# A change to a kernel

A Trainium2 kernel in raw Bass. Each change is traced through the code before it is run; then its result is given, and at the end why.

## The inputs

From the reference program:

~~~python
kernel_name = 'mk_xattn_seq_d1_seqx_r4_17b4b7'
_drawn_inputs = setup_inputs
def setup_inputs(seed: int=0):
    np.random.seed(seed)
    _w = jnp.asarray
    def _rec_inputs():
        import jax
        import jax.numpy as jnp
        _rk = jax.random.key(seed)
        x = -0.000719 + 1.001 * jax.random.normal(jax.random.fold_in(_rk, 1), (8, 512, 320), jnp.float32)
        _lenS = 512 - jax.random.randint(jax.random.fold_in(_rk, 7), (8,), 0, max(1, 512 // 4) + 1, jnp.int32)
        _lenS2 = 512 - jax.random.randint(jax.random.fold_in(_rk, 8), (8,), 0, max(1, 512 // 4) + 1, jnp.int32)
        _ctx_2048P = jax.random.normal(jax.random.fold_in(_rk, 11), (8, 16, 512), jnp.float32)
        _ctx_2048c = jax.random.dirichlet(jax.random.fold_in(_rk, 511), 0.3 * jnp.ones((16,), jnp.float32), (8, 512))
        _ctx_2048t = jnp.einsum('bsk,bkd->bsd', _ctx_2048c, _ctx_2048P)
        _ctx_2048t = _ctx_2048t * jax.lax.rsqrt(jnp.mean(jnp.square(_ctx_2048t)) + 1e-12) * 0.953939
        ctx_2048 = 0.00257118 + 0.99863 * (_ctx_2048t + 0.3 * jax.random.normal(jax.random.fold_in(_rk, 611), (8, 512, 512), jnp.float32))
        fside_S_0 = jax.random.uniform(jax.random.fold_in(_rk, 12), (512,), jnp.float32, 0.0, 0.999706)
        return (x, ctx_2048, fside_S_0)
    x, ctx_2048, fside_S_0 = _rec_inputs()
    def _L0_xattn_setup():
        import jax, jax.numpy as jnp
        import numpy as np
        HEADS = 20
        NUM_TOKENS = 4
        IP_SCALE = 1.0
        SEM_SCALE = 0.5
        RESCALE = 1.0
        EPS = 1e-12
        def _l2norm(x, axis=-1):
            n = jnp.sqrt(jnp.sum(x * x, axis=axis, keepdims=True))
            return x / jnp.maximum(n, EPS)
        key = jax.random.key(seed)
        ks = jax.random.split(key, 10)
        B, S, C = (2, 256, 320)
        T, E = (81, 512)
        inp = {'hidden_states': jax.random.normal(ks[0], (B, S, C), jnp.float32), 'encoder_hidden_states': jax.random.normal(ks[1], (B, T, E), jnp.float32), 'spatial_mask': jax.random.uniform(ks[2], (S,), jnp.float32), 'W_q': jax.random.normal(ks[3], (C, C), jnp.float32) * C ** (-0.5), 'W_k': jax.random.normal(ks[4], (E, C), jnp.float32) * E ** (-0.5), 'W_v': jax.random.normal(ks[5], (E, C), jnp.float32) * E ** (-0.5), 'W_k_ip': jax.random.normal(ks[6], (E, C), jnp.float32) * E ** (-0.5), 'W_v_ip': jax.random.normal(ks[7], (E, C), jnp.float32) * E ** (-0.5), 'W_out': jax.random.normal(ks[8], (C, C), jnp.float32) * C ** (-0.5), 'b_out': jnp.zeros((C,), jnp.float32)}
        return inp
    _L0_xattn_all = _L0_xattn_setup()
    _L0_xattn_in = {k: v for k, v in _L0_xattn_all.items() if k in ('W_q', 'W_k', 'W_v', 'W_k_ip', 'W_v_ip', 'W_out', 'b_out')}
    del _L0_xattn_all
    return {'x': x, 'ctx_2048': ctx_2048, 'fside_S_0': fside_S_0, 'L0_xattn_W_q': _L0_xattn_in['W_q'], 'L0_xattn_W_k': _L0_xattn_in['W_k'], 'L0_xattn_W_v': _L0_xattn_in['W_v'], 'L0_xattn_W_k_ip': _L0_xattn_in['W_k_ip'], 'L0_xattn_W_v_ip': _L0_xattn_in['W_v_ip'], 'L0_xattn_W_out': _L0_xattn_in['W_out'], 'L0_xattn_b_out': _L0_xattn_in['b_out']}
def setup_inputs(seed=0):
    import zlib
    import numpy as np
    out = dict(_drawn_inputs(seed))
    spreads = {'L0_xattn_b_out': (0.0, 0.1)}
    factors = {}
    for name, (base, spread) in spreads.items():
        noise = np.random.default_rng([zlib.crc32(name.encode()), seed]).standard_normal(out[name].shape)
        drawn = base * np.exp(spread * noise) if base else spread * noise
        out[name] = jnp.asarray(drawn.astype(out[name].dtype))
    for name, factor in factors.items():
        out[name] = (out[name] * factor).astype(out[name].dtype)
    return out
~~~

## The kernel

This version passes the check below. Parts that the changes do not touch are left out, as marked.

~~~python
import concourse.bass as bass
from concourse import mybir
from contextlib import ExitStack
def xattn_kernel(
    nc: bass.Bass,
    x: bass.AP,
    ctx: bass.AP,
    spatial_mask: bass.AP,
    w_q: bass.AP,
    w_k: bass.AP,
    w_v: bass.AP,
    w_k_ip: bass.AP,
    w_v_ip: bass.AP,
    w_out: bass.AP,
    b_out: bass.AP,
    out: bass.AP,
):
    fp32 = mybir.dt.float32
    fp16 = mybir.dt.float16
    bf16 = mybir.dt.bfloat16
    ALU = mybir.AluOpType
    ACT = mybir.ActivationFunctionType
    AX = mybir.AxisListType
    B, S, C = x.shape
    E = ctx.shape[2]
    N_IP = 4
    T = ctx.shape[1] - N_IP
    H = 20
    D = C // H
    SCALE = float(D) ** -0.5
    SEM_SCALE = 0.5
    EPS = 1e-12
    TINY = 1e-30
    P = 128
    ST = S // P
    TT = 4
    TP = T // TT
    ET = E // P
    CT = [(c, min(P, C - c)) for c in range(0, C, P)]
    NC = len(CT)
    HIP = H * N_IP
    ALLIP = B * N_IP
    PROB_SCALE = 2.0 ** 14
    GRAM_TOP = 2.0 ** 14
    VW_PART = D + N_IP
    VCOLS = 2 * VW_PART + 1
    RCOLS = VW_PART + 1
    U_COLS = [T - TP * k for k in range(TT)]
    GH = [T * k for k in range(TT)]
    UL = [T * TT + sum(U_COLS[:k]) for k in range(TT)]
    U_ALL = T * TT + sum(U_COLS)
    PAIRS = [(0, 0), (1, 0), (2, 0), (0, 1), (1, 1), (0, 2)]
    KS = len(PAIRS) * D
    HEADS = B * H
    UNITS = HEADS * ST
    GROUP = 5
    ROUND = 2 * GROUP * ST
    ROUNDS = UNITS // ROUND
    LEAD = 6
    PROB_RING, FLAT_RING, TURNED_RING = 10, 4, 8
    POOL_LO = (1, 4, 6)
    q_parts = nc.dram_tensor("q_parts", [B, 3, D, H, S], bf16).ap()
    k_parts = nc.dram_tensor("k_parts", [B, 3, D, H, T], bf16).ap()
    v_parts = nc.dram_tensor("v_parts", [B, H, P, TT * VCOLS], fp16).ap()
    u_parts = nc.dram_tensor("u_parts", [B, P, U_ALL], fp16).ap()
    stack = ExitStack()
    with stack:
        def sb(name, shape, dt):
            return stack.enter_context(nc.sbuf_tensor(name, shape, dt))
        def sem(name):
            return stack.enter_context(nc.semaphore(name))
        ident = sb("ident", [P, P], fp32)
        ident16 = sb("ident16", [P, P], fp16)
        ones_row = sb("ones_row", [1, P], fp32)
        headmask = sb("headmask", [P, NC, H], fp32)
        spreadmask = sb("spreadmask", [P, NC, H], fp32)
        mask_col = sb("mask_col", [P, ST], fp32)
        wq = sb("wq", [P, 2, NC, C], fp16)
        wkv = sb("wkv", [P, 2 * ET * (2 * C + N_IP)], fp16)
        wk = wkv[:, 0:2 * ET * C].rearrange("p (a e c) -> p a e c", a=2, e=ET)
        wvx = wkv[:, 2 * ET * C:].rearrange("p (a e c) -> p a e c", a=2, e=ET)
        wout = sb("wout", [P, NC, C], fp32)
        kip_bd = sb("kip_bd", [P, NC, B, HIP], fp32)
        ip_scores = sb("ip_scores", [P, B, H, ST, N_IP], fp32)
        vip = sb("vip", [P, NC, ALLIP], fp32)
        vw = sb("vw", [96, B, C], fp32)
        scale = sb("scale", [P, 4], fp32)
        kept_scale = sb("kept_scale", [P, B, 2], fp32)
        reduced = sb("reduced", [P, HEADS, ST, RCOLS], fp32)
        norms = sb("norms", [P, UNITS], fp32)
        x_sb = sb("x_sb", [P, 2, ST, C], fp32)
        u_sb = sb("u_sb", [P, 2, U_ALL], fp16)
        v_ring = sb("v_ring", [P, 2, GROUP, TT, VCOLS], fp16)
        probs = sb("probs", [P, PROB_RING, T], fp32)
        neg_max = sb("neg_max", [P, 4], fp32)
        exp_bias = sb("exp_bias", [P, 4], fp32)
        discard = sb("discard", [P, 2, E], fp32)
        out_raw = sb("out_raw", [P, 4, 2, VCOLS], fp32)
        v_sb = sb("v_sb", [P, H, TT, VCOLS], fp16)
        work = sb("work", [P, 2 * NC * S], fp32)
        late = sb("late", [P, 2 * NC * 3 * S // 2], fp32)
# ... lines 102 to 122 left out
        def carve(parts_n, n):
            a = spare[0:parts_n, taken[0]:taken[0] + n]
            taken[0] += n
            assert taken[0] <= HEADS * ST * RCOLS
            return a
        ctx_sb = carve(P, TT * E).rearrange("p (k e) -> p k e", k=TT)
        ctx_t = carve(P, ET * T).bitcast(fp16).rearrange("p (a e t) -> p a e t", a=2, e=ET)
        x_t = carve(P, NC * S).bitcast(fp16).rearrange("p (a c s) -> p a c s", a=2, c=NC)
        wv_raw = carve(P, ET * C).rearrange("p (e c) -> p e c", e=ET)
        ipn_t = carve(P, ET * ALLIP).bitcast(fp16).rearrange("p (a e i) -> p a e i", a=2, e=ET)
        wk_ip = carve(P, ET * C).rearrange("p (e c) -> p e c", e=ET)
        wv_ip = carve(P, ET * C).rearrange("p (e c) -> p e c", e=ET)
        kip_batch = carve(P, NC * HIP).rearrange("p (m c) -> p m c", m=NC)
        ip_rows = carve(ALLIP, 2 * E).rearrange("p (a e) -> p a e", a=2)
        ip_t = carve(P, ET * ALLIP).rearrange("p (e i) -> p e i", e=ET)
        over_probs = probs[:, :, :].rearrange("p s t -> p (s t)")
        wk_raw = over_probs[:, 0:ET * C].rearrange("p (e c) -> p e c", e=ET)
        wq_raw = over_probs[:, ET * C:(ET + NC) * C].rearrange("p (m c) -> p m c", m=NC)
        w_squares = [late[:, n * ET * C:(n + 1) * ET * C].rearrange("p (e c) -> p e c", c=C) for n in range(3)]
        ip_squares = late[0:ALLIP, 3 * ET * C:3 * ET * C + E]
        NS, U = 2 * ST * C, H * ST
        text = late[:, 0:NS].rearrange("p (a s c) -> p a s c", a=2, s=ST)
        square, root = (late[:, NS + n * UNITS:NS + (n + 1) * UNITS] for n in range(2))
        inv_sum = late[:, NS + 2 * UNITS:NS + 2 * UNITS + 2 * U].rearrange("p (a u) -> p a u", a=2)
        vip_bd = kip_bd
        text_t = work[:, :].rearrange("p (a c s) -> p a c s", a=2, c=NC)
        fused, ip_exp = (over_probs[:, n * ST * HIP:(n + 1) * ST * HIP] for n in range(2))
        norm_tmp = [over_probs[:, 2 * ST * HIP + n * U:2 * ST * HIP + (n + 1) * U] for n in range(7)]
        ip_stat3 = sb("ip_stat3", [P, 2 * ST * H], fp32)
        ip_probs_t = sb("ip_probs_t", [96, 2, S], fp32)
        over_u = u_sb[:, :, :].rearrange("p a c -> p (a c)").bitcast(fp32)
        y_sb = over_u[:, 0:ST * C].rearrange("p (s c) -> p s c", s=ST)
        ip_probs = over_u[:, ST * C:ST * C + 2 * ST * HIP].rearrange("p (a s c) -> p a s c", a=2, s=ST)
        bank = [stack.enter_context(nc.psum_tensor(f"bank{j}", [P, 512], fp32)) for j in range(8)]
        def bank16(j):
            return bank[j][:, :].bitcast(fp16)
        GT_COL = [0, 0, P, 3 * P]
        S_BANK, Y_BANK, O_BANK = 0, 4, 6
        S_BANKS = 4
        consts_made = sem("consts_made")
        unwatched = sem("unwatched")
        ip_loaded = sem("ip_loaded")
        ip_weights_loaded = sem("ip_weights_loaded")
        wq_loaded = sem("wq_loaded")
        wq_padded = sem("wq_padded")
        wk_loaded = sem("wk_loaded")
        wv_loaded = sem("wv_loaded")
        wout_loaded = sem("wout_loaded")
        w_sums_ready = sem("w_sums_ready")
        w_top_ready = sem("w_top_ready")
        w_root_ready = sem("w_root_ready")
        w_row_ready = sem("w_row_ready")
        w_hi_split = sem("w_hi_split")
        w_split = sem("w_split")
        top_ready = sem("top_ready")
        top_root_ready = sem("top_root_ready")
        in_hi_split = sem("in_hi_split")
        ipn_hi_split = sem("ipn_hi_split")
        ip_cols_ready = sem("ip_cols_ready")
        kip_ready = sem("kip_ready")
        vip_bd_ready = sem("vip_bd_ready")
        vw_filled = sem("vw_filled")
        vw_ready = sem("vw_ready")
        late_loaded = sem("late_loaded")
        ip_step = sem("ip_step")
        ip_root = sem("ip_root")
        bank_filled = [sem(f"bank_filled{j}") for j in range(8)]
        bank_drained = [sem(f"bank_drained{j}") for j in range(8)]
        x_loaded = sem("x_loaded")
        ctx_loaded = sem("ctx_loaded")
        x_reloaded = [sem(f"x_reloaded{par}") for par in range(2)]
        sumsq_ready = sem("sumsq_ready")
# ... lines 195 to 219 left out
        weight_ready = sem("weight_ready")
        quad_filled = sem("quad_filled")
        unit_done = sem("unit_done")
        norms_done = sem("norms_done")
        out_drained = sem("out_drained")
        head_reduced = sem("head_reduced")
# ... lines 226 to 238 left out
        FIRST_USES = [0, 0, 0, 0, 0, 0, 0, 4]
        IP_USES, IP_AFTER = [1, 1, 1, 1, 0, 0, 0, 0], 2
        USES = [3, 3, 3, 3, 3, 3, 3, 4]
        R1 = 3
        Q_JOB = [(0, 2), (1, 2), (2, 2)]
        XT_JOB = [(0, 1), (1, 1), (2, 1)]
        CT_JOB = [(3, 1), (4, 1), (5, 1), (6, 1)]
        TOP_JOB, SCALE_JOB = (7, 2), (7, 3)
        W_TOP, TOP_0, W_SCALE, SCALE_0 = (7, -3), (7, -2), (7, -1), (7, 0)
        K_JOB = [(3, 2), (4, 2), (5, 2)]
        V_JOB = [(6, 2), (2, 3), (0, 3), (1, 3)]
        IPS_JOB = (7, 1)
        G_JOB, GT_JOB = [(4, 3), (5, 3), (6, 3), (7, 4)], (3, 3)
        def use(job, b):
            j, n = job
            if isinstance(b, int) and b == 0:
                return FIRST_USES[j] + n + (IP_USES[j] if n > IP_AFTER else 0)
            return FIRST_USES[j] + IP_USES[j] + USES[j] * b + n
        def ip_use(j):
            return FIRST_USES[j] + IP_AFTER + 1
        def end_of_phase1(j):
            return FIRST_USES[j] + IP_USES[j] + USES[j] * B
        CTX_COL, X_COL, Q_COL, K_COL = range(4)
        V_DOWN, SEM_DOWN = 2.0 ** -16, 2.0 ** -13
        IN_TOP = 2.0 ** 14
        GRAM_SCALE = GRAM_TOP / IN_TOP ** 2
        SEM_SCALED = IN_TOP * SEM_DOWN
        SQUARE_SCALE = SEM_SCALED ** 2 / GRAM_SCALE
        LOG_SCALE = 9.703125
        SPLIT = [(0, 0), (0, 1), (1, 0)]
        IN_TILES = NC + ET
        CONSTS = 13 + 1 + D
        def apart(eng):
            eng.sem_inc(unwatched, 1)
        def need(eng, signal, count):
            if not isinstance(count, int) or count > 0:
                eng.wait_ge(signal, count)
        def at(rnd, j):
            return rnd + j // ROUND, j % ROUND
        def by_pool(j):
            return j % 8 in POOL_LO
        POOL_LOS = [sum(by_pool(i) for i in range(j)) for j in range(ROUND + 1)]
        def lo_made(eng, rnd, j):
            rnd, j = at(rnd, j)
            if by_pool(j):
                need(eng, pool_lo_ready, POOL_LOS[ROUND] * rnd + POOL_LOS[j] + 1)
            else:
                need(eng, dve_lo_ready, (ROUND - POOL_LOS[ROUND]) * rnd + j - POOL_LOS[j] + 1)
        def landed(eng, rnd, j):
            rnd, j = at(rnd, j)
            need(eng, turned_landed[j % TURNED_RING], 16 * (ROUND // TURNED_RING * rnd + j // TURNED_RING + 1))
        def flat_rows(j):
            return flat[:, j % FLAT_RING]
        block = stack.enter_context(nc.Block())
        def load_group(eng, b, i, n):
            heads = bass.ds(i * GROUP, GROUP)
            for a0, copies in ((0, 3), (3, 2), (5, 1)):
                eng.dma_start(q_ring[a0 * D:(a0 + copies) * D, n], q_parts[b, 0:copies, :, heads, :].rearrange("a d h s -> (a d) h s"))\
                   .then_inc(group_loaded[n], 16)
            for part, (a0, copies) in enumerate(((0, 3), (3, 2), (5, 1))):
                eng.dma_start(k_ring[a0 * D:(a0 + copies) * D, n],
                              k_parts[b, part, :, heads, :].unsqueeze(0).broadcast_to([copies, D, GROUP, T]))\
                   .then_inc(group_loaded[n], 16)
        def load_values(eng, b, i, n):
            eng.dma_start(v_ring[:, n].rearrange("p h k c -> p h (k c)"),
                          v_parts[b, bass.ds(i * GROUP, GROUP), :, :].rearrange("h p c -> p h c")).then_inc(values_loaded[n], 16)
        @block.sync
        def _(sp):
            x_in = x.rearrange("b (s p) c -> b p s c", p=P)
            def load_ctx(b):
                for k in range(TT):
                    sp.dma_start(ctx_sb[:, k, :], ctx[b, k * TP:k * TP + P, :]).then_inc(ctx_loaded, 16)
# ... lines 311 to 329 left out
            def next_batch(b):
                sp.wait_ge(bank_filled[XT_JOB[-1][0]], use(XT_JOB[-1], b))
                sp.dma_start(x_sb[:, 0], x_in[b + 1]).then_inc(x_loaded, 16)
                sp.wait_ge(bank_filled[CT_JOB[-1][0]], use(CT_JOB[-1], b))
                load_ctx(b + 1)
                store_batch(b)
# ... lines 336 to 350 left out
            def turn(rnd, j):
                sp.wait_ge(hi_ready, ROUND * rnd + j + 1)
                apart(sp)
                lo_made(sp, rnd, j)
                apart(sp)
                need(sp, unit_done, ROUND * rnd + j + 1 - TURNED_RING)
                apart(sp)
                sp.dma_start_transpose(turned[:, j % TURNED_RING].rearrange("p a k s -> p (a k) s"),
                                       flat_rows(j).rearrange("p a k t -> p (a k t)")).then_inc(turned_landed[j % TURNED_RING], 16)
# ... lines 360 to 365 left out
            def load_x(b, par):
                sp.dma_start(x_sb[:, par], x_in[b]).then_inc(x_reloaded[par], 16)
            out_v = out.rearrange("b (s p) c -> b p s c", p=P)
            def store_y(b):
                for s in range(ST):
                    sp.wait_ge(y_ready, ST * b + s + 1)
                    sp.dma_start(out_v[b, :, s, :], y_sb[:, s, :]).then_inc(y_stored, 16)
# ... lines 373 to 382 left out
        def _(pool):
# ... lines 384 to 409 left out
            def block_diagonal(bd, src):
                for m, (c0, cn) in enumerate(CT):
                    tokens = src[0:cn, m, :].rearrange("p (b n) -> p b n", b=B)
                    last = nc.gpsimd.tensor_tensor(
                        bd[0:cn, m].rearrange("p b (h n) -> p b h n", n=N_IP), tokens.unsqueeze(2).broadcast_to([cn, B, H, N_IP]),
                        headmask[0:cn, m, :].unsqueeze(1).unsqueeze(3).broadcast_to([cn, B, H, N_IP]), ALU.mult)
                return last
# ... lines 417 to 429 left out
                    pool.wait_ge(bank_filled[IPS_JOB[0]], use(IPS_JOB, b - 1))
                apart(pool)
                for m, (c0, cn) in enumerate(CT):
                    last = nc.gpsimd.tensor_copy(kip_batch[0:cn, m, :], kip_bd[0:cn, m, b, :])
                last.then_inc(kip_ready, 1)
                pool.wait_ge(bank_drained[V_JOB[-1][0]], use(V_JOB[-1], b))
                apart(pool)
                for a in range(2):
                    nc.gpsimd.tensor_copy(v_sb[0:TP, :, :, a * VW_PART + D:(a + 1) * VW_PART],
                                          sem_parts[:, a].unsqueeze(1).broadcast_to([TP, H, TT, N_IP])).then_inc(sem_step, 1)
            batch(0, True)
            with pool.Fori(1, B) as b:
                batch(b, False)
            pool.wait_ge(kip_ready, B)
            block_diagonal(vip_bd, vip).then_inc(vip_bd_ready, 1)
            pool.wait_ge(scores_filled, 1)
            nc.gpsimd.memset(flat[:, :, :, :, TP:P], 0.0).then_inc(flat_padded, 1)
            def remainder(rnd, j):
                pool.wait_ge(hi_ready, ROUND * rnd + j + 1)
                rows = flat_rows(j)
                nc.gpsimd.tensor_tensor(rows[:, 1, :, 0:TP], probs[:, j % PROB_RING, :].rearrange("p (k t) -> p k t", k=TT),
                                        rows[:, 0, :, 0:TP], ALU.subtract).then_inc(pool_lo_ready, 1)
            def weigh(rnd, j):
                lo_made(pool, rnd, j)
                own = probs[:, at(rnd, j)[1] % PROB_RING, :].rearrange("p (k t) -> p k t", k=TT)
                nc.gpsimd.tensor_tensor(own, own, flat_rows(j)[:, 1, :, 0:TP], ALU.add).then_inc(weight_ready, 1)
            def reduce_head(g, slot):
                pool.wait_ge(out_drained, 2 * g + 2)
                apart(pool)
                raw = out_raw[:, 2 * slot:2 * slot + 2].rearrange("p a u c -> p (a u) c")
                nc.gpsimd.tensor_copy(reduced[:, g, :, VW_PART:RCOLS], raw[:, :, VCOLS - 1:VCOLS])
                nc.gpsimd.tensor_tensor(reduced[:, g, :, 0:VW_PART], raw[:, :, 0:VW_PART],
                                        raw[:, :, VW_PART:2 * VW_PART], ALU.add).then_inc(head_reduced, 1)
            REDUCE_AT = LEAD + 3 + ST - 1
            def units(rnd, first):
                for j in range(ROUND):
                    if by_pool(j):
                        remainder(rnd, j)
                    if not (first and j < 2):
                        weigh(rnd, j - 2)
                    if j % ST == REDUCE_AT % ST and not (first and j < REDUCE_AT):
                        reduce_head(ROUND // ST * rnd + (j - REDUCE_AT) // ST, (j - REDUCE_AT) // ST % 2)
            units(0, True)
            with pool.Fori(1, ROUNDS) as rnd:
                units(rnd, False)
            weigh(ROUNDS, -2)
            weigh(ROUNDS, -1)
            for g in range(HEADS - 1 - (REDUCE_AT - ST) // ST, HEADS):
                reduce_head(g, g % 2)
            pool.wait_ge(head_reduced, HEADS)
            def step(b, par, free):
                if free:
                    pool.wait_ge(text_t_filled, (NC + 1) * (b - 1))
                    apart(pool)
                    apart(pool)
                pool.wait_ge(inv_sum_ready, b + 1)
                apart(pool)
                red_b = reduced[:, bass.ds(b * H, H), :, 0:D]
                inv_b = inv_sum[:, par, :].rearrange("p (h s) -> p h s", s=ST)
                nc.gpsimd.tensor_tensor(text[:, par].rearrange("p s (h d) -> p h s d", d=D), red_b,
                                        inv_b.unsqueeze(3).broadcast_to([P, H, ST, D]), ALU.mult)\
                  .then_inc(text_ready, 1)
            step(0, 0, False)
            step(1, 1, False)
            with pool.Fori(1, B // 2) as pair:
                for par in range(2):
                    step(2 * pair + par, par, True)
        @block.scalar
        def _(act):
# ... lines 499 to 507 left out
            def scale_root(b):
                act.wait_ge(top_ready, b + 1)
                nc.scalar.activation(top[:, 1, :], top[:, 0, :], ACT.Sqrt, scale=IN_TOP ** -2).then_inc(top_root_ready, 1)
# ... lines 511 to 517 left out
            def weight_first(w, raw, n):
                nc.scalar.activation(w[:, 0, :, 0:C], raw, ACT.Identity, scale=w_scale[:, n:n + 1]).then_inc(w_hi_split, 1)
            weight_first(wq, wq_raw, 2)
            def ip_tokens():
                act.wait_ge(bank_filled[0], ip_use(0))
                nc.scalar.activation(ip_t, bank[0][:, 0:ET * ALLIP].rearrange("p (e i) -> p e i", e=ET), ACT.Copy)\
                  .then_inc(bank_drained[0], 1)
                act.wait_ge(bank_filled[1], ip_use(1))
                nc.scalar.activation(ipn_t[:, 0], bank[1][:, 0:ET * ALLIP].rearrange("p (e i) -> p e i", e=ET),
                                     ACT.Copy, scale=IN_TOP).then_inc(ipn_hi_split, 1)
                act.wait_ge(bank_drained[1], ip_use(1))
# ... lines 529 to 544 left out
                def ip_columns():
                    nc.scalar.activation(wvx[:, :, :, C:C + N_IP].rearrange("p a e c -> p (a e) c"),
                                         ipn_t[:, :, :, bass.ds(b * N_IP, N_IP)].rearrange("p a e c -> p (a e) c"), ACT.Copy)\
                      .then_inc(ip_cols_ready, 1)
                if not first:
                    ip_columns()
                def middle(t):
                    j, cn = (Q_JOB + K_JOB)[t], CT[t % NC][1]
                    n = S if t < NC else T
                    act.wait_ge(bank_drained[j[0]], use(j, b))
                    nc.scalar.activation(parts[0:cn, t, 1, 0:n], resid[0:cn, t % R1, 0:n], ACT.Copy).then_inc(mid_split, 1)
# ... lines 556 to 602 left out
                for k in range(1, TT):
                    src = bank16(GT_JOB[0])[0:TP, GT_COL[k]:GT_COL[k] + k * P].rearrange("p (i t) -> p i t", t=P)[:, :, 0:TP]
                    last_copy = nc.scalar.activation(u_sb[0:TP, 1, GH[k]:GH[k] + k * TP].rearrange("p (i t) -> p i t", t=TP), src, ACT.Copy)
                last_copy.then_inc(bank_drained[GT_JOB[0]], 1)
            batch(0, True, False)
            with act.Fori(1, B - 1) as b:
                batch(b, False, False)
            batch(B - 1, False, True)
            act.wait_ge(parts_saved, 1 + 16 * 2 * NC * B)
            act.wait_ge(v_saved, 1 + 16 * B)
            act.wait_ge(u_saved, 1 + 16 * B)
            def shift(rnd, j):
                rnd, j = at(rnd, j)
                act.wait_ge(row_max_found, ROUND * rnd + j + 1)
                nc.scalar.activation(exp_bias[:, j % 4:j % 4 + 1], neg_max[:, j % 4:j % 4 + 1], ACT.Copy, bias=LOG_SCALE)\
                  .then_inc(bias_ready, 1)
            def exp(rnd, j):
                act.wait_ge(bias_ready, ROUND * rnd + j + 1)
                need(act, norms_done, ROUND * rnd + j + 1 - PROB_RING)
                nc.scalar.activation(probs[:, j % PROB_RING, :], bank[S_BANK + j % S_BANKS][:, 0:T], ACT.Exp,
                                     bias=exp_bias[:, j % 4:j % 4 + 1]).then_inc(probs_ready, 1)
            def hi(rnd, j, first):
                act.wait_ge(probs_ready, ROUND * rnd + j + 1)
                if not (first and j < FLAT_RING):
                    landed(act, rnd, j - FLAT_RING)
                    need(act, weight_ready, ROUND * rnd + j + 1 - FLAT_RING)
                nc.scalar.activation(flat_rows(j)[:, 0, :, 0:TP], probs[:, j % PROB_RING, :].rearrange("p (k t) -> p k t", k=TT),
                                     ACT.Copy).then_inc(hi_ready, 1)
            def drain_out(g, pair, slot):
                act.wait_ge(unit_done, ST * g + 2 * pair + 2)
                need(act, head_reduced, g - 1)
                nc.scalar.activation(out_raw[:, 2 * slot + pair].rearrange("p u c -> p (u c)"),
                                     bank[O_BANK + pair][:, 0:2 * VCOLS], ACT.Copy).then_inc(out_drained, 1)
            DRAIN_AT = LEAD + 2
            LOAD_AT = 9
            def units(rnd, b, half, u_par, first, last):
                for j in range(ROUND):
                    if first and j == 0:
                        shift(0, 0)
                    exp(rnd, j)
                    if not (last and j == ROUND - 1):
                        shift(rnd, j + 1)
                    hi(rnd, j, first)
                    if j % 2 == (DRAIN_AT + 1) % 2 and not (first and j < DRAIN_AT + 1):
                        g, st = (j - DRAIN_AT) // ST, (j - DRAIN_AT) % ST
                        drain_out(ROUND // ST * rnd + g, st // 2, g % 2)
                    n = j // (ROUND // 2)
                    if j % (ROUND // 2) == LOAD_AT and not (first and n == 0) and not (last and n == 1):
                        free = 1 - n
                        act.wait_ge(scores_filled, ROUND * rnd + n * ROUND // 2)
                        act.wait_ge(unit_done, ROUND * rnd + n * ROUND // 2)
                        nb, i = (b, half * 2 + 1) if n == 0 else (b, 2) if half == 0 else (b + 1, 0)
                        load_group(act, nb, i, free)
                        load_values(act, nb, i, free)
                    if j == 15 and half == 0 and u_par is not None:
                        act.wait_ge(quad_filled, ROUND * rnd)
                        act.dma_start(u_sb[:, u_par, :], u_parts[b + 1]).then_inc(u_loaded, 16)
            units(0, 0, 0, None, True, False)
            units(1, 0, 1, None, False, False)
            with act.Fori(0, B // 2 - 1) as pair:
                for par in range(2):
                    for half in range(2):
                        units(4 * pair + 2 + 2 * par + half, 2 * pair + 1 + par, half, par, False, False)
            units(ROUNDS - 2, B - 1, 0, None, False, False)
            units(ROUNDS - 1, B - 1, 1, None, False, True)
            for u in range(UNITS - DRAIN_AT, UNITS):
                if u % 2 == 1:
                    drain_out(u // ST, u % ST // 2, u // ST % 2)
            act.wait_ge(square_ready, 1)
            nc.scalar.activation(root, square, ACT.Sqrt).then_inc(root_ready, 1)
            def ip_exps(b):
                act.wait_ge(ip_fused, b + 1)
                nc.scalar.activation(ip_exp, fused, ACT.Exp, scale=SEM_SCALE).then_inc(ip_exp_ready, 1)
            def step(b, par):
                for c, (c0, cn) in enumerate(CT):
                    act.wait_ge(text_t_filled, (NC + 1) * b + c + 1)
                    nc.scalar.activation(text_t[0:cn, par, c, :], bank[c][0:cn, 0:S], ACT.Copy).then_inc(text_t_ready, 1)
                act.wait_ge(text_t_filled, (NC + 1) * b + NC + 1)
                nc.scalar.activation(ip_probs_t[0:HIP, par, :], bank[NC][0:HIP, 0:S], ACT.Copy).then_inc(text_t_ready, 1)
# ... lines 682 to 693 left out
        def _(dve):
            def squares(b):
                for n_done, k in enumerate([*range(TT, TT + ST), *range(TT)]):
# ... lines 697 to 702 left out
                    a, n, pn = (ctx_sb[0:TP, k, :], E, TP) if k < TT else (x_sb[:, 0, k - TT, :], C, P)
                    nc.vector.scalar_tensor_tensor(discard[0:pn, k % 2, 0:n], a, 1.0, a, ALU.mult, ALU.mult,
                                                   accum_out=sumsq[0:pn, k:k + 1]).then_inc(sumsq_ready, 1)
                dve.wait_ge(sumsq_ready, (TT + ST) * (b + 1))
                nc.vector.tensor_reduce(row_max[0:TP, 0:1], sumsq[0:TP, 0:TT], AX.X, ALU.max)
                nc.vector.tensor_reduce(row_max[:, 1:2], sumsq[:, TT:TT + ST], AX.X, ALU.max).then_inc(row_max_ready, 1)
            def find_top(job, job_b, b):
                dve.wait_ge(bank_filled[job[0]], use(job, job_b))
                nc.vector.tensor_reduce(top[:, 0, :], bank[job[0]][0:1, 0:2 * P].rearrange("p (a t) -> p a t", a=2), AX.X, ALU.max)\
                  .then_inc(bank_drained[job[0]], 1)
                dve.wait_ge(bank_drained[job[0]], use(job, job_b))
                nc.vector.tensor_scalar(top[:, 0, :], top[:, 0, :], TINY, None, ALU.max).then_inc(top_ready, 1)
            def make_scales(b):
                dve.wait_ge(top_root_ready, b + 1)
                bound = top[:, 1, :]
                nc.vector.reciprocal(scale_row[:, CTX_COL:X_COL + 1], bound).then_inc(scale_row_ready, 1)
                nc.vector.tensor_scalar(scale_row[:, K_COL:K_COL + 2], w_top[:, 2, 0:2], bound[:, 0:1], None, ALU.mult)\
                  .then_inc(scale_row_ready, 1)
                nc.vector.tensor_scalar(scale_row[:, Q_COL:Q_COL + 1], w_top[:, 1, 2:3], bound[:, 1:2], None, ALU.mult)\
                  .then_inc(scale_row_ready, 1)
            def spread_scales(job, job_b, b):
                dve.wait_ge(bank_filled[job[0]], use(job, job_b))
                nc.vector.tensor_copy(kept_scale[:, b, 0:1], bank[job[0]][:, 4:5])
                nc.vector.tensor_copy(kept_scale[:, b, 1:2], bank[job[0]][:, CTX_COL:CTX_COL + 1])
                nc.vector.tensor_copy(scale[:, :], bank[job[0]][:, 0:4]).then_inc(bank_drained[job[0]], 1)
# ... lines 728 to 753 left out
            def weight_rest(w, raw, col, nth):
                dve.wait_ge(w_hi_split, nth)
                nc.vector.scalar_tensor_tensor(w[:, 1, :, 0:C], raw, w_scale[:, col:col + 1], w[:, 0, :, 0:C], ALU.mult,
                                               ALU.subtract).then_inc(w_split, 1)
# ... lines 758 to 803 left out
                def residual(t):
                    j, c0, cn = (Q_JOB + K_JOB)[t], *CT[t % NC]
                    n, col = (S, Q_COL) if t < NC else (T, K_COL)
                    dve.wait_ge(hi_split, 2 * NC * b + t + 1)
                    dve.wait_ge(parts_split, 2 * NC * b + t + 1)
                    nc.vector.scalar_tensor_tensor(resid[0:cn, t % R1, 0:n], bank[j[0]][0:cn, 0:n], scale[0:cn, col:col + 1],
                                                   parts[0:cn, t, 0, 0:n], ALU.mult, ALU.subtract)\
                      .then_inc(bank_drained[j[0]], 1)
# ... lines 812 to 828 left out
                def gram(k):
                    j, n = G_JOB[k], U_COLS[k]
                    full = bank[j[0]]
                    dve.wait_ge(gram_hi_split, TT * b + k + 1)
                    if n > TP:
                        dve.wait_ge(gram_hi2_split, (TT - 1) * b + k + 1)
                        nc.vector.scalar_tensor_tensor(u_sb[0:TP, 1, UL[k] + TP:UL[k] + n], full[0:TP, TP:n], 2.0 * GRAM_SCALE,
                                                       gram_hi2[:, k % 2, 0:n - TP], ALU.mult, ALU.subtract)
                    nc.vector.scalar_tensor_tensor(u_sb[0:TP, 1, UL[k]:UL[k] + TP], full[0:TP, 0:TP], GRAM_SCALE,
                                                   u_sb[0:TP, 1, GH[k] + k * TP:GH[k] + (k + 1) * TP],
                                                   ALU.mult, ALU.subtract).then_inc(bank_drained[j[0]], 1)
                if last:
                    dve.wait_ge(bank_filled[TOP_JOB[0]], use(TOP_JOB, b))
                    dve.sem_inc(bank_drained[TOP_JOB[0]], 1)
                    gram(0)
                    dve.wait_ge(bank_filled[SCALE_JOB[0]], use(SCALE_JOB, b))
                    dve.sem_inc(bank_drained[SCALE_JOB[0]], 1)
                else:
                    find_top(TOP_JOB, b, b + 1)
                    make_scales(b + 1)
                    gram(0)
                    dve.wait_ge(bank_drained[V_JOB[-1][0]], use(V_JOB[-1], b))
                    spread_scales(SCALE_JOB, b, b + 1)
                for k in range(1, TT):
                    gram(k)
            batch(0, True, False)
            with dve.Fori(1, B - 1) as b:
                batch(b, False, False)
            batch(B - 1, False, True)
            def row_maximum(rnd, j):
                dve.wait_ge(scores_filled, ROUND * rnd + j + 1)
                need(dve, bias_ready, ROUND * rnd + j - 3)
                nc.vector.tensor_reduce(neg_max[:, j % 4:j % 4 + 1], bank[S_BANK + j % S_BANKS][:, 0:T], AX.X, ALU.max, negate=True)\
                  .then_inc(row_max_found, 1)
            def norm(rnd, j):
                rnd, j = at(rnd, j)
                v = ROUND * rnd + j
                dve.wait_ge(quad_filled, v + 1)
                dve.wait_ge(weight_ready, v + 1)
                nc.vector.scalar_tensor_tensor(discard[:, j % 2, 0:T], bank[Y_BANK + j % 2][:, 0:T], 1.0, probs[:, j % PROB_RING, :],
                                               ALU.mult, ALU.mult,
                                               accum_out=norms[:, bass.ds(v, 1)]).then_inc(norms_done, 1)
            def lo(rnd, j):
                rnd, j = at(rnd, j)
                dve.wait_ge(hi_ready, ROUND * rnd + j + 1)
                rows = flat_rows(j)
                nc.vector.tensor_tensor(rows[:, 1, :, 0:TP], probs[:, j % PROB_RING, :].rearrange("p (k t) -> p k t", k=TT),
                                        rows[:, 0, :, 0:TP], ALU.subtract).then_inc(dve_lo_ready, 1)
            def units(rnd, first):
                for j in range(ROUND):
                    row_maximum(rnd, j)
                    if not (first and j < LEAD + 1):
                        norm(rnd, j - LEAD - 1)
                    if not (first and j == 0) and not by_pool((j - 1) % ROUND):
                        lo(rnd, j - 1)
            units(0, True)
            with dve.Fori(1, ROUNDS) as rnd:
                units(rnd, False)
            lo(ROUNDS, -1)
            for j in range(-LEAD - 1, 0):
                norm(ROUNDS, j)
            dve.wait_ge(head_reduced, HEADS)
            dve.wait_ge(norms_done, UNITS)
            nc.vector.tensor_scalar(square, norms[:, :], 0.0, SQUARE_SCALE, ALU.max, ALU.mult).then_inc(square_ready, 1)
            dve.wait_ge(late_loaded, 16 * (1 + B))
            dve.wait_ge(root_ready, 1)
            fused3 = fused.rearrange("p (u n) -> p u n", n=N_IP)
            exp3 = ip_exp.rearrange("p (u n) -> p u n", n=N_IP)
            stat, stat2 = ip_stat3[:, 0:U], ip_stat3[:, U:2 * U]
            def over_tokens(a):
                return a.unsqueeze(2).broadcast_to([P, U, N_IP])
            ELEM = 14
            def elem(b, par, free):
                step = ELEM * b
                done = [0]
                def then(ins):
                    ins.then_inc(elem_step, 1)
                    done[0] += 1
                    dve.wait_ge(elem_step, step + done[0])
# ... lines 908 to 941 left out
            def residual_add(b, half, par, free=True):
                dve.wait_ge(x_reloaded[par], 16 * (half + 1))
                for s in range(ST):
                    dve.wait_ge(y_filled, ST * b + s + 1)
                    if free:
                        dve.wait_ge(y_stored, 16 * ST * b)
                    nc.vector.tensor_tensor(y_sb[:, s, :], bank[4 + s][:, 0:C], x_sb[:, par, s, :], ALU.add)\
                      .then_inc(y_ready, 1)
# ... lines 950 to 963 left out
        def _(pe):
            pe.wait_ge(consts_made, CONSTS)
            def row(job, cols, n, i):
                return nc.tensor.transpose(bank[job[0]][0:1, i * P:i * P + n], cols[0:n, i:i + 1], ident[0:n, 0:n])
            def tops(job, job_b, b):
                pe.wait_ge(row_max_ready, b + 1)
                row(job, row_max, P, 0)
                row(job, row_max, P, 1).then_inc(bank_filled[job[0]], 1)
            def scales(job, job_b, b):
                pe.wait_ge(bank_drained[job[0]], use(job, job_b) - 1)
                pe.wait_ge(scale_row_ready, 3 * (b + 1))
                nc.tensor.matmul(bank[job[0]][:, 0:5], ones_row[:, :], scale_row[:, :], start=True, stop=True)\
                  .then_inc(bank_filled[job[0]], 1)
            def first_scales():
                pe.wait_ge(w_sums_ready, 3)
                for i in range(3):
                    last = row(W_TOP, w_sums, P, i)
                last.then_inc(bank_filled[W_TOP[0]], 1)
                pe.wait_ge(bank_drained[W_TOP[0]], use(W_TOP, 0))
                tops(TOP_0, 0, 0)
                pe.wait_ge(bank_drained[TOP_0[0]], use(TOP_0, 0))
                pe.wait_ge(w_row_ready, 1)
                nc.tensor.matmul(bank[W_SCALE[0]][:, 0:3], ones_row[:, :], w_row[:, :], start=True, stop=True)\
                  .then_inc(bank_filled[W_SCALE[0]], 1)
                scales(SCALE_0, 0, 0)
# ... lines 989 to 1010 left out
                def free(job):
                    count = use(job, b) - 1
                    if not isinstance(count, int) or count > 0:
                        pe.wait_ge(bank_drained[job[0]], count)
                def products(out, terms):
                    n = 0
                    for stationary, moving in terms:
                        for a, m in SPLIT:
                            n += 1
                            last = nc.tensor.matmul(out, stationary(a), moving(m), start=(n == 1), stop=(n == len(SPLIT) * len(terms)))
                    return last
# ... lines 1022 to 1075 left out
                def gram(k):
                    j = G_JOB[k]
                    free(j)
                    products(bank[j[0]][0:TP, 0:U_COLS[k]],
                             [(lambda a, e=e: ctx_t[:, a, e, k * TP:(k + 1) * TP], lambda a, e=e: ctx_t[:, a, e, k * TP:T])
                              for e in range(ET)]).then_inc(bank_filled[j[0]], 1)
# ... lines 1082 to 1085 left out
                else:
                    tops(TOP_JOB, b, b + 1)
                gram(1)
                if last_batch:
                    free(SCALE_JOB)
                    pe.sem_inc(bank_filled[SCALE_JOB[0]], 1)
                else:
                    scales(SCALE_JOB, b, b + 1)
                gram(2)
                gram(3)
                free(GT_JOB)
                pe.wait_ge(gram_hi_split, TT * b + TT - 1)
                for k in range(1, TT):
                    for i in range(k):
                        last = nc.tensor.transpose(bank16(GT_JOB[0])[0:TP, GT_COL[k] + i * P:GT_COL[k] + i * P + TP],
                                                   u_sb[0:TP, 1, GH[i] + k * TP:GH[i] + (k + 1) * TP], ident16[0:TP, 0:TP])
                last.then_inc(bank_filled[GT_JOB[0]], 1)
            batch(0, True, False)
            with pe.Fori(1, B - 1) as b:
                batch(b, False, False)
            batch(B - 1, False, True)
            for j in range(8):
                pe.wait_ge(bank_drained[j], end_of_phase1(j))
            def scores(rnd, j):
                rnd, j = at(rnd, j)
                n, h, st = j // (GROUP * ST), j // ST % GROUP, j % ST
                if j % (GROUP * ST) == 0:
                    pe.wait_ge(group_loaded[n], 16 * 6 * (rnd + 1))
                need(pe, probs_ready, ROUND * rnd + j + 1 - S_BANKS)
                nc.tensor.matmul(bank[S_BANK + j % S_BANKS][:, 0:T], q_ring[:, n, h, st * P:(st + 1) * P], k_ring[:, n, h, :],
                                 start=True, stop=True).then_inc(scores_filled, 1)
            def unit(rnd, j, par, ahead):
                n, h, st = j // (GROUP * ST), j // ST % GROUP, j % ST
                y, o = bank[Y_BANK + st % 2][:, 0:T], bank[O_BANK + st // 2][:, (st % 2) * VCOLS:(st % 2 + 1) * VCOLS]
                both = turned[0:TP, j % TURNED_RING]
                if ahead:
                    scores(rnd, j + LEAD)
                if j % (GROUP * ST) == 0:
                    pe.wait_ge(values_loaded[n], 16 * (rnd + 1))
                landed(pe, rnd, j)
                need(pe, norms_done, ROUND * rnd + j - 1)
                if st % 2 == 0:
                    need(pe, out_drained, ROUND // 2 * rnd + j // 2 - 1)
                for k in range(TT):
                    hi_k = both[:, 0, k, :]
                    nc.tensor.matmul(o, hi_k, v_ring[0:TP, n, h, k, :], start=(k == 0), stop=False)
                    nc.tensor.matmul(y, hi_k, u_sb[0:TP, par, GH[k]:GH[k] + T], start=(k == 0), stop=False)
                    last = nc.tensor.matmul(y[:, k * TP:T], hi_k, u_sb[0:TP, par, UL[k]:UL[k] + U_COLS[k]], start=False,
                                            stop=(k == TT - 1))
                last.then_inc(quad_filled, 1)
                for k in range(TT):
                    last = nc.tensor.matmul(o, both[:, 1, k, :], v_ring[0:TP, n, h, k, :], start=False, stop=(k == TT - 1))
                last.then_inc(unit_done, 1)
            def units(rnd, par, last):
                for j in range(ROUND):
                    unit(rnd, j, par, not last or j + LEAD < ROUND)
            for j in range(LEAD):
                scores(0, j)
            pe.wait_ge(u_loaded, 32)
            units(0, 0, False)
            units(1, 0, False)
            with pe.Fori(0, B // 2 - 1) as pair:
                for par in range(2):
                    pe.wait_ge(u_loaded, 16 * (2 * pair + par + 2))
                    apart(pe)
                    with pe.Fori(0, 2) as half:
                        units(4 * pair + 2 + 2 * par + half, 1 - par, False)
            pe.wait_ge(u_loaded, 16 * B)
            units(ROUNDS - 2, 1, False)
            units(ROUNDS - 1, 1, True)
            pe.wait_ge(wout_loaded, 32)
            pe.wait_ge(vip_bd_ready, 1)
            for b in range(B):
                if b == Y_BANK:
                    pe.wait_ge(norms_done, UNITS)
                    pe.wait_ge(out_drained, 2 * HEADS)
                for c, (r0, rn) in enumerate(CT):
# ... lines 1163 to 1165 left out
            def text_transposes(b, par, free):
                pe.wait_ge(text_ready, b + 1)
                if free:
                    pe.wait_ge(text_t_ready, (NC + 1) * b)
                for c, (c0, cn) in enumerate(CT):
                    for s in range(ST):
                        last = nc.tensor.transpose(bank[c][0:cn, s * P:(s + 1) * P], text[:, par, s, c0:c0 + cn], ident[:, :])
                    last.then_inc(text_t_filled, 1)
                pe.wait_ge(ip_probs_ready, b + 1)
                for s in range(ST):
                    last = nc.tensor.transpose(bank[NC][0:HIP, s * P:(s + 1) * P], ip_probs[:, par, s, :], ident[:, :])
                last.then_inc(text_t_filled, 1)
            def project(b, par, free):
                pe.wait_ge(text_t_ready, (NC + 1) * (b + 1))
                for s in range(ST):
                    if free:
                        pe.wait_ge(y_ready, ST * (b - 1) + s + 1)
                    y = bank[4 + s][:, 0:C]
                    for c, (c0, cn) in enumerate(CT):
                        nc.tensor.matmul(y, text_t[0:cn, par, c, s * P:(s + 1) * P], wout[0:cn, c, :], start=(c == 0), stop=False)
                    nc.tensor.matmul(y, ip_probs_t[0:HIP + 1, par, s * P:(s + 1) * P], vw[0:HIP + 1, b, :], start=False,
                                     stop=True).then_inc(y_filled, 1)
# ... lines 1188 to 1198 left out
INPUTS = ["x", "ctx_2048", "fside_S_0", "L0_xattn_W_q", "L0_xattn_W_k", "L0_xattn_W_v", "L0_xattn_W_k_ip",
          "L0_xattn_W_v_ip", "L0_xattn_W_out", "L0_xattn_b_out"]
def kernel(**inputs):
# ... lines 1202 to 1208 left out
    for name in INPUTS:
# ... lines 1210 to 1213 left out
        args.append(nc.dram_tensor(f"in_{name}", a.shape, mybir.dt.from_np(a.dtype), kind="ExternalInput").ap())
    args.append(nc.dram_tensor("result", inputs["x"].shape, mybir.dt.float32, kind="ExternalOutput").ap())
# ... lines 1216 to 1219 left out
~~~

## The check

Each version is built for the chip and then run in the instruction-level simulator with its race detector on. The run must end, and the outputs must be finite and agree with the reference within bounds. A version can fail by a data race, a semaphore race, a deadlock, NaN or inf, wrong values, a read of memory that it has not written, or a refusal by the build. The simulator fills memory that was never written with NaN and refuses most reads of bytes that still belong to an earlier tile.

## Change 1, to the kernel above

~~~diff
--- before.py
+++ after.py
@@ -58,7 +58,7 @@
     ROUNDS = UNITS // ROUND
     LEAD = 6
     PROB_RING, FLAT_RING, TURNED_RING = 10, 4, 8
-    POOL_LO = (1, 4, 6)
+    POOL_LO = (0, 2, 4, 6)
     q_parts = nc.dram_tensor("q_parts", [B, 3, D, H, S], bf16).ap()
     k_parts = nc.dram_tensor("k_parts", [B, 3, D, H, T], bf16).ap()
     v_parts = nc.dram_tensor("v_parts", [B, H, P, TT * VCOLS], fp16).ap()
@@ -157,8 +157,8 @@
         def bank16(j):
             return bank[j][:, :].bitcast(fp16)
         GT_COL = [0, 0, P, 3 * P]
-        S_BANK, Y_BANK, O_BANK = 0, 4, 6
-        S_BANKS = 4
+        S_BANK, Y_BANK, O_BANK = 0, 2, 6
+        S_BANKS, Y_BANKS = 2, 4
         consts_made = sem("consts_made")
         unwatched = sem("unwatched")
         ip_loaded = sem("ip_loaded")
@@ -460,7 +460,7 @@
                 nc.gpsimd.tensor_copy(reduced[:, g, :, VW_PART:RCOLS], raw[:, :, VCOLS - 1:VCOLS])
                 nc.gpsimd.tensor_tensor(reduced[:, g, :, 0:VW_PART], raw[:, :, 0:VW_PART],
                                         raw[:, :, VW_PART:2 * VW_PART], ALU.add).then_inc(head_reduced, 1)
-            REDUCE_AT = LEAD + 3 + ST - 1
+            REDUCE_AT = LEAD + 1 + ST - 1
             def units(rnd, first):
                 for j in range(ROUND):
                     if by_pool(j):
@@ -633,7 +633,7 @@
                 need(act, head_reduced, g - 1)
                 nc.scalar.activation(out_raw[:, 2 * slot + pair].rearrange("p u c -> p (u c)"),
                                      bank[O_BANK + pair][:, 0:2 * VCOLS], ACT.Copy).then_inc(out_drained, 1)
-            DRAIN_AT = LEAD + 2
+            DRAIN_AT = LEAD
             LOAD_AT = 9
             def units(rnd, b, half, u_par, first, last):
                 for j in range(ROUND):
@@ -865,8 +865,8 @@
                 v = ROUND * rnd + j
                 dve.wait_ge(quad_filled, v + 1)
                 dve.wait_ge(weight_ready, v + 1)
-                nc.vector.scalar_tensor_tensor(discard[:, j % 2, 0:T], bank[Y_BANK + j % 2][:, 0:T], 1.0, probs[:, j % PROB_RING, :],
-                                               ALU.mult, ALU.mult,
+                own = probs[:, j % PROB_RING, :]
+                nc.vector.scalar_tensor_tensor(own, bank[Y_BANK + j % Y_BANKS][:, 0:T], 1.0, own, ALU.mult, ALU.mult,
                                                accum_out=norms[:, bass.ds(v, 1)]).then_inc(norms_done, 1)
             def lo(rnd, j):
                 rnd, j = at(rnd, j)
@@ -1116,14 +1116,14 @@
                                  start=True, stop=True).then_inc(scores_filled, 1)
             def unit(rnd, j, par, ahead):
                 n, h, st = j // (GROUP * ST), j // ST % GROUP, j % ST
-                y, o = bank[Y_BANK + st % 2][:, 0:T], bank[O_BANK + st // 2][:, (st % 2) * VCOLS:(st % 2 + 1) * VCOLS]
+                y, o = bank[Y_BANK + j % Y_BANKS][:, 0:T], bank[O_BANK + st // 2][:, (st % 2) * VCOLS:(st % 2 + 1) * VCOLS]
                 both = turned[0:TP, j % TURNED_RING]
                 if ahead:
                     scores(rnd, j + LEAD)
                 if j % (GROUP * ST) == 0:
                     pe.wait_ge(values_loaded[n], 16 * (rnd + 1))
                 landed(pe, rnd, j)
-                need(pe, norms_done, ROUND * rnd + j - 1)
+                need(pe, norms_done, ROUND * rnd + j + 1 - Y_BANKS)
                 if st % 2 == 0:
                     need(pe, out_drained, ROUND // 2 * rnd + j // 2 - 1)
                 for k in range(TT):
~~~

### Trace

**Step 1. The diff, hunk by hunk.**
- `POOL_LO = (0, 2, 4, 6)`: which engine makes the low part of `flat`; touches `POOL_LOS`, `pool_lo_ready`, `dve_lo_ready`.
- `S_BANK, Y_BANK, O_BANK = 0, 2, 6` and `S_BANKS, Y_BANKS = 2, 4`: scores in banks 0-1, y in banks 2-5, o in banks 6-7. The late `if b == Y_BANK` also moves.
- `REDUCE_AT` goes from 12 to 10: Pool's `reduce_head` placement.
- `DRAIN_AT` goes from 8 to 6: ScalarE's `drain_out` placement and its tail.
- `norm`: reads y bank `j % Y_BANKS`, and writes its product over `probs` instead of `discard`.
- `unit`: y bank `j % Y_BANKS`, wait `norms_done >= ROUND*rnd + j + 1 - Y_BANKS`.

Sizes: T=508, TP=127, ST=4, HEADS=160, UNITS=640, ROUND=40, ROUNDS=16.

**Step 2. Do the low-part counts still name the right producer?** Even j is Pool's, so `POOL_LOS[40]` = 20. For j=0, `lo_made` waits for pool count 20·rnd+1. For j=39 it waits for dve count 20·rnd+39-20+1 = 20·rnd+20. Pool issues `remainder(j)` in its iteration j. VectorE issues `lo(rnd, j - 1)` when `(j - 1) % ROUND` is odd; j=0 gives 39, skipped only when first. The tail `lo(ROUNDS, -1)` is unit 639, with 39 % 8 = 7, so it is VectorE's. Totals are 320 and 320, with nothing double or missing.

**Step 3. Does `remainder(0)` collide with Pool's pad?** The memset writes `flat[..., TP:P]`, while `remainder` writes `0:TP`. The columns are disjoint. `remainder(0)` also waits for `hi_ready` 1. The wait on `flat_padded` is in left-out lines, and its producer did not move.

**Step 4. Score banks.** `scores(j)` writes bank j%2 after `probs_ready >= j-1`, so exp(j-2) has finished. That exp waited for `bias_ready`, whose shift waited for `row_max_found`, so both readers of the bank are ordered before the write. Round seam: 40 % 2 = 0. For j=40 the bank is 0 and the wait is 39, meaning exp(38), also bank 0. Correct.

**Step 5. y banks.** Unit v writes bank 2+v%4. The previous owner is v-4, whose norm brings `norms_done` to v-3, and the new wait is v+1-4. Unit 4 waits for 1; units 0-3 wait for nothing, after `end_of_phase1` on all banks. Unit 40 waits for 37, meaning norm(36), with 36%4=0 and 40%4=0. `norm` applies `at`, so for rnd=1, j=-7 it becomes 33 in round 0: bank 2+1, and unit 33 wrote 2+1. VectorE reads one y bank while TensorE fills another, so the rule against two engines in one bank × quadrant, in the Trainium skill's PSUM page, is kept. Within a unit, `quad_filled` rides on the last y matmul; the matmuls after it go to the o bank only.

**Step 6. Can `norm` overwrite `probs`?** Readers of slot v%10: hi(v), the low part of v, weigh(v), norm(v). `norm` waits for `weight_ready >= v+1`. weigh(v) waited in `lo_made`, and the low part waited for hi_ready. So all earlier readers are finished. Next writer: exp(v+10) waits for `norms_done >= v+1`, which now orders the write-after-write as well. Example: exp(10) waits for 1 and overwrites slot 0 after norm(0).

Is the operand form legal? One PSUM input, one SBUF input, fp32 SBUF output of shape [128, 508] at exactly the second input's addresses. The overlap is total, element for element, and `scalar_tensor_tensor` with two tensor inputs cannot use both ports on one source. `weigh` already makes `own` both input and output. The accumulated sum takes the same product, so the values of `norms` do not change.

**Step 7. After the loop, is `probs` reused safely?** `fused`, `ip_exp` and `norm_tmp` lie over `probs`. VectorE does `dve.wait_ge(norms_done, UNITS)` before `square` and everything later; ScalarE's `ip_exps` waits for `ip_fused`. The lines of `elem` are partly left out, but they come after that wait. Closed for the printed code.

**Step 8. Drains.** DRAIN_AT=6: at odd ScalarE iteration J≥7, unit J-6 is the second of its pair. J=7: g=0, st=1, pair 0, wait `unit_done >= 2`. J=9: st=3, pair 1, wait 4. J=1 of round r: (-5)//4=-2, (-5)%4=3, head 10r-2, pair 1, slot 0, wait 4(10r-2)+4 = 40r-4: unit 40r-5 done, right. J=39 last round: unit 633. The tail range(634, 640) takes 635, 637, 639. Total 320 drains, as `out_drained 2*HEADS` needs.

TensorE's wait for unit v (even): v/2-1 drains, i.e. the pair (v-4, v-3) in the same o bank. Unit 4 waits for 1. Holds.

**Step 9. Reductions.** REDUCE_AT=10: at j%4==2, j≥10. j=10 gives head 0 and waits `out_drained >= 2`, reached at ScalarE iteration 9. j=2 in a later round gives (-8)//4=-2, slot 0. j=38 last round gives head 157. Tail: 159-(6//4)=158, so heads 158 and 159. None lost or repeated. `drain_out` waits for `head_reduced >= g-1`, so head g-2 in the same slot has been reduced before it is overwritten.

**Step 10. Does two score banks with LEAD=6 deadlock?** Start: scores(5) needs exp(3). exp(3) needs row maximum 3, and hi(0)-hi(2) have no flat waits. Passes. After `u_loaded`, scores(6) needs exp(4), and that needs row maximum 4 from scores(4) and hi(3), both free.

General unit v on TensorE: scores(v+6) waits for exp(v+4). That needs ScalarE through iteration v+3: hi(v+3) wants landed(v-1) and weigh(v-1); a drain there wants unit v-3. landed(v-1) wants its low part and unit v-9. weigh(v-1) is in Pool iteration v+1, after hi(v+1) at most. The shift inside iteration v+3 wants row maximum v+4, and scores(v+4) was issued before unit v-2. VectorE reaches it after norm(v-4), which wants unit v-4 and weigh(v-4), and lo(v+2), which wants hi(v+2). All are earlier than unit v.

ScalarE iteration J: shift(J+1) needs scores(J+1), behind unit J-6. That unit wants landed(J-6), norm(J-10) (VectorE iteration J-3) and a drain from iteration J-3. The drain at J wants unit J-6, behind scores(J), which needs exp(J-2). Every arrow points backward.

**Step 11. Pool against ScalarE.** Pool iteration 10 waits for hi(10), then weighs 8 (low part by Pool), then reduces head 0 from the ScalarE drain at 9. hi(12) wants weigh(8). The drain of head g at iteration 4g+7 wants head g-2, reduced in Pool iteration 4g+2, which needs only hi(4g+2) and the drain at 4g+1. No cycle. Odd weigh(j-2) wants lo(j-2) in VectorE iteration j-1, whose norm(j-8) wants weigh(j-8). Also acyclic.

**Step 12. Loads.** At iteration 9 of a half, ScalarE waits for `unit_done >= 40·rnd + 20n`. Unit 40r-1 stands behind scores(40r+5), which wants exp(40r+3), already issued at iteration 40r+9. Passable.

**Step 13. The tail with `b == Y_BANK`.** b=0,1 now run before the wait, and b=2 waits for `norms_done` 640 and `out_drained` 320. Per-b bank use is in left-out lines (1163-1165); `Y_BANK` marking the first bank not holding scores fits bank b. Banks 0-1 held scores 638 and 639. TensorE has passed landed(639), which follows hi(639) and exp(639), so those banks are free. On TensorE the awaited norms and drains depend only on units already issued, and the ScalarE and VectorE tails run them first. `text_transposes` and `project` on banks 2-5 come after this wait on the same queue.

**Step 14. Weighing.** No fault was found in the printed lines. The riskiest new access is `norm` writing over `probs`, closed by `dve.wait_ge(weight_ready, v + 1)` on one side and `need(act, norms_done, ROUND * rnd + j + 1 - PROB_RING)` on the other. Next is the two-deep score ring, closed by `probs_ready` and the acyclic order of steps 10 and 11. The remaining doubt sits in left-out lines of SyncE and the late phase. The forecast is that this version passes.

Verdict before the run: it passes the check (chance of passing: 88 in 100).

### Result

The version passed the check. It also gave the right result on a Trainium2 chip.

## Why change 1 passed

A near version failed with a data race:

~~~text
RaceCondition: Single-core race (core 0)
WRITE(discard) without proper synchronization with prior op WRITE(discard) which is DVE instruction #409, but this WRITE is only synchronized with DVE instructions through #408.
[cut]
~~~

From that version to this one:

~~~diff
--- before.py
+++ after.py
@@ -866,6 +866,6 @@
                 dve.wait_ge(quad_filled, v + 1)
                 dve.wait_ge(weight_ready, v + 1)
-                nc.vector.scalar_tensor_tensor(discard[:, j % 2, 0:T], bank[Y_BANK + j % Y_BANKS][:, 0:T], 1.0, probs[:, j % PROB_RING, :],
-                                               ALU.mult, ALU.mult,
+                own = probs[:, j % PROB_RING, :]
+                nc.vector.scalar_tensor_tensor(own, bank[Y_BANK + j % Y_BANKS][:, 0:T], 1.0, own, ALU.mult, ALU.mult,
                                                accum_out=norms[:, bass.ds(v, 1)]).then_inc(norms_done, 1)
             def lo(rnd, j):
~~~

The place most easily broken is the output of `norm`. In the kernel before the change, `discard[:, j % 2, 0:T]` was two deep, and TensorE's `need(pe, norms_done, ROUND * rnd + j - 1)` made unit v wait for norm(v-2). Since norm(v) waits on `quad_filled`, its write was ordered behind the previous write of the same slot.

With `Y_BANKS` = 4 the wait is `ROUND * rnd + j + 1 - Y_BANKS`, so unit v waits only for norm(v-4). That wait then no longer orders norm(v) behind norm(v-2). The near version kept `discard` with this wait, and the message names WRITE(discard) against a prior WRITE(discard), #409, synchronized only through #408. The pair norm(v) and norm(v-2) is likely; the message gives no unit numbers.

This version writes `own`, slot v%10 of `probs`. Its earlier accesses are ordered by `dve.wait_ge(weight_ready, v + 1)`, and the next writer, exp(v+10), by `need(act, norms_done, ROUND * rnd + j + 1 - PROB_RING)`. `norms` gets a separate column per unit. The rule behind the message: a VectorE write needs a semaphore path to the prior VectorE write of the same bytes, or an explicit drain between the two; queue order did not count.

The trace in hindsight. The forecast was right. Step 6 decided it: it ordered every earlier reader of the `probs` slot by `weight_ready` and the next writer by `norms_done`. It did not see why the write had to leave `discard`, although step 5 had the weaker wait in hand. The counts of steps 2, 4, 5, 8 and 9 recount as written, such as drains 635, 637, 639 and heads 158 and 159. Step 7 (`elem`) and step 13 (per-`b` bank use) rested partly on left-out lines, and step 13's reading that iteration `b` uses bank `b` was a guess at them; the pass and the correct chip result settle both for this run.

To carry over. When a change deepens one ring and loosens its wait, check every other buffer on the same path, a throwaway output included, whose shallower ring was ordered only through the old wait.
